# A change to a kernel

A Trainium2 kernel in raw Bass. Each change is traced through the code before it is run; then its result is given, and at the end why.

## The inputs

From the reference program:

~~~python
kernel_name = 'mk_metaformer_d1_conv_nhwc768_r2_e43b19'
~~~

The reference program's inputs, by name, type and shape:

~~~text
x: float32 [4, 32, 32, 384]
L0_conv_in_proj_w: float32 [384, 384]
L0_conv_conv_w: float32 [192, 1, 3, 3]
L0_conv_conv_b: float32 [192]
L0_conv_x_proj_w: float32 [4, 56, 192]
L0_conv_dt_projs_w: float32 [4, 192, 24]
L0_conv_dt_projs_b: float32 [4, 192]
L0_conv_A_logs: float32 [768, 16]
L0_conv_Ds: float32 [768]
L0_conv_out_norm_g: float32 [192]
L0_conv_out_norm_b: float32 [192]
L0_conv_out_proj_w: float32 [384, 192]
L0_ffn_Wg: float32 [8, 384]
L0_ffn_bg: float32 [8]
L0_ffn_W1: float32 [8, 469, 384]
L0_ffn_W2: float32 [8, 469, 384]
L0_ffn_W3: float32 [8, 384, 469]
~~~

## The kernel

This version passes the check below. Parts that the changes do not touch are left out, as marked.

~~~python
from contextlib import ExitStack
import concourse.bass as bass
from concourse import mybir
F32 = mybir.dt.float32
BF16 = mybir.dt.bfloat16
I32 = mybir.dt.int32
U32 = mybir.dt.uint32
ALU = mybir.AluOpType
ACT = mybir.ActivationFunctionType
AX_X = mybir.AxisListType.X
P = 128
NB, HH, WW, DM = 4, 32, 32, 384
L = HH * WW
DI, NS, R, ND = 192, 16, 24, 4
PAIRS = NB // 2
CG = 3
KC = DM // P
TT = L // P
HALF = 512
NE, F = 8, 469
FC = 4
TOK = NB * L
TILES = TOK // P
NT = TILES + NE
PW = WW + 2
# ... lines 26 to 32 stand in the diff
MEAN, RSTD = DM, DM + 1
MAX_LOG = 80.5
F_LAST = F - (FC - 1) * P
def build(nc, x, w_in, conv_w, conv_b, w_xd, w_dt, bias_row, a_log, d_skip, ln_g, ln_b, w_out,
          w_gate, b_gate, w1, w2, w3, sel, ident_d, half_ones, tri_d, out):
    ctx = ExitStack()
    with ctx:
# ... lines 40 to 43 left out
        def sems(*ns):
            return [sem(n) for n in ns]
        z_dram = nc.dram_tensor("z_dram", [P, CG * L], F32, kind="Internal").ap()
        bc_dram = nc.dram_tensor("bc_dram", [ND, 4 * NS, L], F32, kind="Internal").ap()
        step_dram = nc.dram_tensor("step_dram", [ND, 2, P, CG * L], F32, kind="Internal").ap()
        t_dram = nc.dram_tensor("t_dram", [TOK, ROW], F32, kind="Internal").ap()
        ident = sb("ident", [P, P])
# ... lines 51 to 66 left out
        ARENA = 51640
        arena = sb("arena", [P, ARENA])
        top = [0]
        def carve(n):
            at = top[0]
            top[0] += n
            assert top[0] <= ARENA, top[0]
            return arena[:, at:at + n]
        GL = CG * L
        g3 = lambda ap: ap.rearrange("p (j l) -> p j l", j=CG)
        xin = [carve(GL).rearrange("p (t c) -> p t c", t=TT) for _ in range(2)]
        ring_at = top[0]
        X3 = [carve(CG * HALF).rearrange("p (j l) -> p j l", j=CG) for _ in range(IN_ARENA)]
        xd = [carve(L) for _ in range(2)]
        bc_at = top[0]
        Bs = [carve(HALF) for _ in range(B_RING)]
        Cs = [carve(HALF) for _ in range(C_RING)]
# ... lines 84 to 88 left out
        steps = [[carve(CG * HALF).rearrange("p (j l) -> p j l", j=CG) for _ in range(2)] for _ in range(2)]
        top[0] = post_at + 2 * TT * ROW + L
# ... lines 91 to 94 left out
        A = carve(ND * CG * NS).rearrange("p (k j n) -> p k j n", k=ND, j=CG)
        wout = carve(2 * DM).rearrange("p (c m) -> p c m", c=2)
        cw = carve(CG * 9).rearrange("p (j t) -> p j t", j=CG)
        cb = carve(CG)
        brow = carve(1)
        dsk = carve(ND * CG).rearrange("p (k j) -> p k j", k=ND)
# ... lines 101 to 106 stand in the diff
        delta3, du3 = ([g3(t) for t in ts_] for ts_ in (delta, du))
        xc3, y3 = g3(xc), g3(y)
        yT3 = delta3[0]
        xnT = [arena[:, ring_at + b * GL:ring_at + (b + 1) * GL].rearrange("p (k l) -> p k l", k=KC)
               for b in range(2)]
        pad_at = ring_at + 2 * GL
        padf = arena[:, pad_at:pad_at + CG * PW * PW]
# ... lines 114 to 116 left out
        tap = [arena[:, taps_at + i * L:taps_at + (i + 1) * L] for i in range(2)]
        win = du[0][:, 0:KC * DM].rearrange("p (k m) -> p k m", k=KC)
        zs = arena[:, taps_at + 2 * L:taps_at + 2 * L + GL]
        zs3 = g3(zs)
# ... lines 121 to 126 stand in the diff
        wdt = y[:, CG * ND * P:2 * CG * ND * P].rearrange("p (k j m) -> p k j m", k=ND, j=CG)
        top[0] = post_at
        trow = carve(2 * TT * ROW).rearrange("p (t c) -> p t c", t=2 * TT)
        row_of = trow.rearrange("p (t b) c -> p t b c", b=2)
# ... lines 131 to 136 left out
        tn = [arena[:, xc_at + i * DM:xc_at + (i + 1) * DM] for i in range(4)]
        tnT = [arena[:, xc_at + (4 + i) * DM:xc_at + (5 + i) * DM].rearrange("p (k m) -> p k m", k=KC)
# ... lines 139 to 174 left out
        xsT = [carve(KC * P).rearrange("p (k m) -> p k m", k=KC) for _ in range(2)]
        act1 = [carve(F) for _ in range(2)]
        hid = [carve(F) for _ in range(2)]
        hidT = [carve(FC * P).rearrange("p (k m) -> p k m", k=FC) for _ in range(2)]
        yo = [carve(DM) for _ in range(2)]
# ... lines 180 to 182 left out
        psum = ctx.enter_context(nc.psum_tensor("psum", [P, 8, HALF], F32))
        bank = [psum[:, i, :] for i in range(8)]
        Yps, dups, dA = psum[:, 0:CG, :], psum[:, CG:2 * CG, :], [bank[6], bank[7]]
        V3 = [psum[:, 2 + 2 * j:4 + 2 * j, :].rearrange("p h n -> p (h n)") for j in range(CG)]
        s_const, s_setup, s_vset, s_alog = sems("const_loaded", "setup_done", "dve_setup", "a_log_clamped")
        s_x = sems("x_loaded_0", "x_loaded_1")
        s_var, s_std, s_xn, s_xTps, s_xT, s_win, s_proj, s_xh, s_z, s_zst, s_pad, s_conv, s_xc, s_xcr = sems(
# ... lines 190 to 192 left out
        (s_wprep, s_xdps, s_xd, s_vps, s_abs, s_e, s_ln, s_u, s_vread, s_relu, s_delta,
         s_delta_v, s_du) = sems(
# ... lines 195 to 198 left out
        s_b = [sem(f"b_loaded_{u}") for u in range(B_RING)]
        s_c = [sem(f"c_loaded_{u}") for u in range(C_RING)]
        s_dst = sems("delta_stored_0", "delta_stored_1")
        s_dust = sems("du_stored_0", "du_stored_1")
        s_steps = sems("step_loaded_0", "step_loaded_1")
# ... lines 204 to 209 stand in the diff
        s_xr = sems("x_again_0", "x_again_1")
        s_ops, s_t, s_tv, s_ts, s_cols, s_tn, s_tTps, s_tT, s_gps, s_gate, s_tst = sems(
            "out_in_psum", "t_ready", "t_var_ready", "t_std_ready", "row_columns", "tn_ready",
            "tnT_in_psum", "tnT_ready", "gate_in_psum", "gate_ready", "t_stored")
        s_prod, s_taps, s_vch, s_ach, s_iota = sems(
            "tap_product", "taps_summed", "dve_chain", "act_chain", "iotas_ready")
        s_wl, s_hot, s_cum, s_slot, s_tile, s_num, s_sorted, s_first = sems(
# ... lines 217 to 219 left out
        s_yst = sems("y_tile_stored_0", "y_tile_stored_1")
        s_gap, s_xnn, s_eTps, s_eT, s_h, s_sil, s_hid, s_hTps, s_hT, s_yps, s_yo = sems(
# ... lines 222 to 224 left out
        BY_POOL = CG - 1
        ORDER = (0, BY_POOL, 1)
        GROUPS = 2 * TT // 4
        STEPS = ND * 2 * NS
# ... lines 229 to 237 stand in the diff
        @block.sync
        def _(sp):
# ... lines 240 to 246 stand in the diff
            sp.dma_start(win, w_in).then_inc(s_win, 16)
            for dst, src in ((mean_w[:, :], half_ones), (tri[:, :], tri_d), (A, a_log),
                             (cw, conv_w), (cb, conv_b), (brow, bias_row), (dsk, d_skip), (lng, ln_g),
                             (lnb, ln_b), (wout, w_out), (wg[:, :, :], w_gate),
                             (bg[:, :], b_gate.partition_broadcast(P))):
                sp.dma_start(dst, src).then_inc(s_const, 16)
            for p in range(PAIRS):
# ... lines 254 to 270 left out
                def load_steps(g):
                    kk, _, half, _, _ = place(g * NS)
                    count = 16 * (2 * p + kk // 2 + 1)
                    sp.wait_ge(s_dst[kk % 2], count)
                    sp.wait_ge(s_dust[kk % 2], count)
                    for q in range(2):
                        src = g3(step_dram[kk, q])[:, :, half * HALF:(half + 1) * HALF]
                        sp.dma_start(steps[g % 2][q], src).then_inc(s_steps[g % 2], 16)
                def load_rows(s, to, row, loaded):
                    kk, _, half, n, _ = place(s)
                    for b in range(2):
# ... lines 282 to 292 stand in the diff
                        sp.wait_ge(s_hc, c - C_RING + 1)
                    load_rows(s, Cs[c % C_RING], 2 * NS, s_c[c % C_RING])
                for i in range(ND):
                    sp.wait_ge(s_xd, 2 * (ND * p + i + 1))
                    sp.dma_start(bc_dram[PREP[i]], xd[i % 2][64:128, :]).then_inc(s_bcst[i], 16)
                    if i:
                        store_steps(i - 1)
                    if i == 2:
                        load_steps(0)
# ... lines 302 to 309 stand in the diff
                for s in range(STEPS):
                    kk, g, _, n, first = place(s)
                    if n == 0 and first and kk + 1 < ND:
                        sp.wait_ge(s_bcst[kk + 1], 16 * (p + 1))
# ... lines 314 to 329 stand in the diff
                x_again(0)
                x_again(1)
                if p + 1 == PAIRS:
                    sp.wait_ge(s_var2, 2 * PAIRS)
                    for k in range(KC):
                        sp.dma_start(W1[:, k, :], w1[k]).then_inc(s_wl, 16)
                for g in range(GROUPS):
                    sp.wait_ge(s_cols, GROUPS * p + g + 1)
                    for b in range(2):
                        at = (2 * p + b) * L + 2 * g * P
                        sp.dma_start(t_dram[at:at + 2 * P, :].rearrange("(t q) c -> q t c", q=P),
                                     row_of[:, 2 * g:2 * g + 2, b, :]).then_inc(s_tst, 16)
                    if p + 1 == PAIRS and g < KC:
                        sp.dma_start(W2[:, g, :], w2[g]).then_inc(s_wl, 16)
            sp.wait_ge(s_ops, 16 * PAIRS)
# ... lines 345 to 348 left out
        def _(g):
# ... lines 350 to 354 left out
            for p in range(PAIRS):
                if p:
                    g.wait_ge(s_xfree, STEPS * p)
                    g.memset(padf, 0.0).then_inc(s_pad, 1)
                for t in range(1, 9):
# ... lines 360 to 362 left out
                    g.tensor_tensor(acc3[:, BY_POOL, :], acc3[:, BY_POOL, :], tap[t % 2], ALU.add).then_inc(s_taps, 1)
                for i, kk in enumerate(PREP):
                    if i >= 2:
                        g.wait_ge(s_dust[i % 2], 16 * (2 * p + 1))
                    for j in range(CG):
                        n, d = CG * (ND * p + i) + j + 1, delta3[i % 2][:, j, :]
                        if i < ND - 1:
                            done = CG * ((ND - 1) * p + i) + j + 1
                            g.wait_ge(s_relu, n)
                            g.wait_ge(s_ln, n)
                            g.tensor_tensor(d, d, g3(ln_e)[:, j, :], ALU.add).then_inc(s_delta, 1)
                            g.wait_ge(s_delta, done)
                        else:
                            g.wait_ge(s_delta_v, CG * p + j + 1)
                        g.tensor_tensor(du3[i % 2][:, j, :], d, (xc3 if kk < 2 else xcT3)[:, j, :], ALU.mult)\
                         .then_inc(s_du, 1)
                def input_of(s):
# ... lines 380 to 397 stand in the diff
                        g.wait_ge(s_state, states_before(c + 1))
                    x = X3[c % RING]
                    g.tensor_tensor(x, x, Cs[c % C_RING][:, None, :].to_broadcast([P, CG, HALF]), ALU.mult)\
                     .then_inc(s_hc, 1)
                g.wait_ge(s_zld, 16 * (p + 1))
                for h in range(2):
                    cs = slice(h * HALF, (h + 1) * HALF)
                    g.wait_ge(s_yg, 2 * CG * p + CG * h + 1)
                    for b in range(2):
                        src = slice(64 * b, 64 * b + 64)
                        ins = g.tensor_tensor(yz3[0:64, b, cs], y3[src, 0, cs], g3(z2)[src, 0, cs], ALU.mult)
                    ins.then_inc(s_yzp, 1)
            g.wait_ge(s_ops, 16 * PAIRS)
# ... lines 411 to 414 left out
            g.iota(block_no, [[2 * TT, PAIRS], [1, TT], [TT, 2]], base=0, channel_multiplier=0, **small_ok)\
# ... lines 416 to 418 left out
            g.tensor_tensor(number_of[:, :, 0, :], in_tile, block_no[:, :, None].to_broadcast([P, TILES, NT]),
                            ALU.mult).then_inc(s_num, 1)
            g.wait_ge(s_tst, 16 * 2 * GROUPS * PAIRS)
            g.wait_ge(s_first, 1)
            def load_rows(k, rows):
                g.indirect_dma_start(xs[k], None, t_dram, bass.IndirectOffsetOnAxis(rows, 0)).then_inc(s_xs[k], 16)
            for k in range(4):
                load_rows(k, first_rows[:, k:k + 1])
            def store_rows(n, k, more):
                g.wait_ge(s_gap, n + 1)
                g.wait_ge(s_yo, n + 1)
                g.tensor_tensor(gap[:, k:k + 1], one[:, :], one[:, :], ALU.mult).then_inc(s_gap, 1)
# ... lines 431 to 442 left out
        def _(a):
            count = [0]
            def own(ins):
                count[0] += 1
                ins.then_inc(s_ach, 1)
                a.wait_ge(s_ach, count[0])
            def norm_std(p, b):
                cols = slice(b * TT, (b + 1) * TT)
                a.wait_ge(s_var, 2 * p + b + 1)
                a.activation(rstd_in[:, cols], rstd_in[:, cols], ACT.Sqrt).then_inc(s_std, 1)
            for p in range(PAIRS):
# ... lines 454 to 463 left out
                def xh_out(q):
                    j, h = ORDER[q // 2], q % 2
                    a.wait_ge(s_proj, p * 12 + q + 1)
                    a.activation(pad[:, j, 1 + 16 * h:17 + 16 * h, 1:1 + WW],
                                 bank[2 + q].rearrange("p (h w) -> p h w", w=WW), ACT.Copy).then_inc(s_xh, 1)
                def z_out(q):
                    a.wait_ge(s_proj, p * 12 + 6 + q + 1)
                    j, h = q // 2, q % 2
                    a.activation(zs3[:, j, h * HALF:(h + 1) * HALF], bank[2 + q], ACT.Silu).then_inc(s_z, 1)
                def product(t):
                    src = pad[:, BY_POOL, t // 3:t // 3 + HH, t % 3:t % 3 + WW]
                    if t == 0:
                        a.wait_ge(s_xh, p * 6 + 4)
                        a.activation(acc3[:, BY_POOL, :].rearrange("p (h w) -> p h w", w=WW), src, ACT.Identity,
                                     bias=cb[:, BY_POOL:BY_POOL + 1], scale=cw[:, BY_POOL, 0:1]).then_inc(s_prod, 1)
# ... lines 479 to 481 left out
                    a.activation(tap[t % 2].rearrange("p (h w) -> p h w", w=WW), src, ACT.Copy,
                                 scale=cw[:, BY_POOL, t:t + 1]).then_inc(s_prod, 1)
# ... lines 484 to 512 left out
                if p == 0:
                    a.wait_ge(s_alog, 1)
                    own(a.activation(A, A, ACT.Exp))
                    own(a.mul(A, A, -1.0))
                def xd_out(i):
                    c = ND * p + i
                    if i >= 2:
                        a.wait_ge(s_vps, CG * (c - 1))
                        a.wait_ge(s_bcst[i - 2], 16 * (p + 1))
                    for h in range(2):
# ... lines 523 to 528 stand in the diff
                for i in range(ND):
                    c, par = ND * p + i, i % 2
                    E3 = g3(E[par])
                    if i >= 2:
                        a.wait_ge(s_relu, CG * (c - 1))
# ... lines 534 to 546 stand in the diff
                        if i:
                            a.wait_ge(s_relu, n - CG)
# ... lines 549 to 562 stand in the diff
                                 scale=A[:, KORDER[kk], j, n:n + 1]).then_inc(s_dA, 1)
                def keep_state(s):
                    kk, _, _, n, _ = place(s)
                    c = STEPS * p + s
                    at = 0 if KORDER[kk] >= 2 else HALF - 1
                    a.wait_ge(s_scan, CG * (c + 1))
                    a.activation(state[:, n, :], X3[c % RING][:, :, at], ACT.Copy).then_inc(s_state, 1)
                def y_out(g):
                    kk, _, half, _, _ = place(g * NS)
                    cs, rows = slice(half * HALF, (half + 1) * HALF), slice(16 * half, 16 * half + 16)
                    a.wait_ge(s_xfree, STEPS * p + (g + 1) * NS)
                    if kk % 2 == 0:
                        a.activation((yT3 if kk else y3)[:, :, cs], Yps, ACT.Copy).then_inc(s_yev, 1)
                        return
                    for j in range(CG):
                        to = (y3 if kk == 3 else yT3)[:, j, :].rearrange("p (v u) -> p u v", v=WW)[:, rows, :]
                        ins = a.activation(to, Yps[:, j, :].rearrange("p (u v) -> p u v", v=WW), ACT.Copy)
# ... lines 580 to 598 stand in the diff
                    a.wait_ge(s_yc, 2 * p + h + 1)
                    a.activation(sq3[:, :, cs], y3[:, :, cs], ACT.Square).then_inc(s_sq, 1)
                for h in range(2):
# ... lines 602 to 616 stand in the diff
                            n = 16 * p + q
                            a.wait_ge(s_tTps, n + 1)
                            if q >= 2:
                                a.wait_ge(s_gps, n - 1)
                            a.activation(tnT[q % 2], bank[q % 2][:, 0:KC * P].rearrange("p (k m) -> p k m", k=KC),
                                         ACT.Copy).then_inc(s_tT, 1)
# ... lines 623 to 625 left out
            def xsT_out(n, u):
                a.wait_ge(s_eTps, n + 1)
                a.activation(xsT[u], bank[0][:, 0:KC * P].rearrange("p (k m) -> p k m", k=KC), ACT.Copy)\
# ... lines 629 to 643 left out
        def _(v):
            count = [0]
            def own(ins):
                count[0] += 1
                ins.then_inc(s_vch, 1)
                v.wait_ge(s_vch, count[0])
            v.memset(eps5[:, :], 1e-5)
            v.memset(one[:, :], 1.0).then_inc(s_vset, 1)
            def norm_stats(p, b):
                rows = range(b * TT, (b + 1) * TT)
                v.wait_ge(s_x[b], 16 * (p + 1))
                for q in rows:
                    ins = v.bn_stats(small_in[:, q, :], xin[b][:, q - b * TT, :])
                own(ins)
                for q in rows:
                    ins = v.bn_aggr(mv_in[:, q, :], small_in[:, q, :])
                own(ins)
                v.tensor_scalar(rstd_in[:, b * TT:(b + 1) * TT], mv_in[:, b * TT:(b + 1) * TT, 1], 1e-6, None,
                                ALU.add).then_inc(s_var, 1)
            def norm_rows(p, b):
                cols = slice(b * TT, (b + 1) * TT)
                v.wait_ge(s_std, 2 * p + b + 1)
                own(v.reciprocal(rstd_in[:, cols], rstd_in[:, cols]))
                for t in range(TT):
                    q = b * TT + t
                    v.tensor_scalar(xin[b][:, t, :], xin[b][:, t, :], mv_in[:, q, 0:1], rstd_in[:, q:q + 1],
                                    ALU.subtract, ALU.mult).then_inc(s_xn, 1)
            for p in range(PAIRS):
# ... lines 672 to 675 left out
                if p == 0:
                    v.wait_ge(s_const, 16 * N_CONST)
                    v.tensor_scalar(A, A, MAX_LOG, None, ALU.min).then_inc(s_alog, 1)
# ... lines 679 to 696 left out
                for i in range(ND):
# ... lines 698 to 705 left out
                    for j in range(CG):
                        v.wait_ge(s_u, CG * c + j + 1)
                        u3, e3 = g3(one_e)[:, j, :], g3(E[par])[:, j, :]
                        own(v.scalar_tensor_tensor(u3, u3, -1.0, e3, ALU.add, ALU.subtract))
                        d = delta3[par][:, j, :]
                        v.tensor_tensor(d, d, u3, ALU.subtract).then_inc(s_relu, 1)
                        if i == ND - 1:
                            v.wait_ge(s_relu, CG * c + j + 1)
                            v.wait_ge(s_ln, CG * c + j + 1)
                            v.tensor_tensor(d, d, g3(ln_e)[:, j, :], ALU.add).then_inc(s_delta_v, 1)
                v.wait_ge(s_ln, CG * ND * (p + 1))
                v.wait_ge(s_delta_v, CG * (p + 1))
                v.wait_ge(s_delta, CG * (ND - 1) * (p + 1))
                v.wait_ge(s_relu, CG * ND * (p + 1))
                v.wait_ge(s_du, CG * ND * (p + 1))
                def input_of(s):
# ... lines 722 to 753 stand in the diff
                    v.tensor_tensor(y3[:, :, cs], y3[:, :, cs],
                                    bank[h][:, None, :].to_broadcast([P, CG, HALF]), ALU.subtract)\
                     .then_inc(s_yc, 1)
                def scale(h):
                    cs = slice(h * HALF, (h + 1) * HALF)
                    v.wait_ge(s_std2, 2 * p + h + 1)
                    own(v.reciprocal(std[:, cs], std[:, cs]))
                    v.wait_ge(s_sq, 2 * p + h + 1)
                    v.tensor_tensor(y3[:, :, cs], y3[:, :, cs], std[:, None, cs].to_broadcast([P, CG, HALF]),
                                    ALU.mult).then_inc(s_yn, 1)
                def times_z(h):
                    cs = slice(h * HALF, (h + 1) * HALF)
                    v.wait_ge(s_yg, 2 * CG * p + CG * h + 2)
                    for b in range(2):
                        src = slice(64 * b, 64 * b + 64)
                        v.tensor_tensor(yz3[64:128, b, cs], y3[src, 1, cs], g3(z2)[src, 1, cs], ALU.mult)
                    v.wait_ge(s_yg, 2 * CG * p + CG * h + 3)
                    v.tensor_tensor(yz3[:, 2, cs], y3[:, 2, cs], g3(z2)[:, 2, cs], ALU.mult).then_inc(s_yz, 1)
                scale(0)
                scale(1)
# ... lines 774 to 779 stand in the diff
                v.wait_ge(s_yzp, 2 * (p + 1))
                for g in range(GROUPS):
                    rows, cols = range(4 * g, 4 * g + 4), slice(4 * g, 4 * g + 4)
                    for q in rows:
                        v.wait_ge(s_ops, 16 * p + q + 1)
                        v.tensor_tensor(trow[:, q, 0:DM], bank[4 + q % 4][:, 0:DM], trow[:, q, 0:DM], ALU.add)\
# ... lines 786 to 793 left out
                    v.tensor_scalar(rstd[:, cols], mv[:, cols, 1], 1e-5, None, ALU.add).then_inc(s_tv, 1)
                    v.wait_ge(s_ts, GROUPS * p + g + 1)
                    own(v.reciprocal(rstd[:, cols], rstd[:, cols]))
                    for q in rows:
                        if q >= 4:
                            v.wait_ge(s_tTps, 16 * p + q - 3)
                        v.tensor_scalar(tn[q % 4], trow[:, q, 0:DM], mv[:, q, 0:1], rstd[:, q:q + 1],
                                        ALU.subtract, ALU.mult).then_inc(s_tn, 1)
                    v.tensor_copy(trow[:, cols, MEAN], mv[:, cols, 0])
                    v.tensor_copy(trow[:, cols, RSTD], rstd[:, cols]).then_inc(s_cols, 1)
                    if p + 1 < PAIRS:
# ... lines 805 to 807 left out
                v.tensor_tensor(gate[:, p * 2 * TT:(p + 1) * 2 * TT, :],
                                bank[2][:, 0:2 * TT * NE].rearrange("p (t e) -> p t e", e=NE),
                                bg[:, None, :].to_broadcast([P, 2 * TT, NE]), ALU.add).then_inc(s_gate, 1)
            v.wait_ge(s_gate, PAIRS)
# ... lines 812 to 818 left out
            v.tensor_tensor(hot, bc(rev), best[:, :, None].to_broadcast(E3), ALU.is_equal).then_inc(s_hot, 1)
# ... lines 820 to 841 left out
            v.tensor_tensor(in_tile, iota_n[:, None, :].to_broadcast([P, TILES, NT]),
                            tile_f[:, :, None].to_broadcast([P, TILES, NT]), ALU.is_equal).then_inc(s_tile, 1)
            v.tensor_tensor(in_place, iota_m[:, None, :].to_broadcast([P, TILES, P]),
                            place_f[:, :, None].to_broadcast([P, TILES, P]), ALU.is_equal).then_inc(s_num, 1)
            v.wait_ge(s_tile, 1)
            v.tensor_scalar(number_of[:, :, 1, :], in_tile, lane[:, :], None, ALU.mult).then_inc(s_num, 1)
# ... lines 848 to 856 left out
            v.tensor_scalar(first_rows[:, :], number1[:, 0:4], -1.0, 0.0, ALU.add, ALU.max).then_inc(s_first, 1)
# ... lines 858 to 861 left out
            def norm(n, k, f):
# ... lines 863 to 865 left out
                v.tensor_scalar(xn[k % 2], xs[k][:, 0:DM], xs[k][:, MEAN:MEAN + 1], xs[k][:, RSTD:RSTD + 1],
                                ALU.subtract, ALU.mult).then_inc(s_xnn, 1)
            def gated(n, k):
# ... lines 869 to 871 left out
                v.tensor_tensor(hid[u], act1[u], bank[3 + u][:, 0:F], ALU.mult).then_inc(s_hid, 1)
# ... lines 873 to 879 left out
            def y_out(n, k, stored):
# ... lines 881 to 884 left out
                at = slice(n, n + 1) if isinstance(n, int) else bass.ds(n, 1)
                v.tensor_scalar(move[:, k:k + 1, :], moves[:, at, :], 0.0, None, ALU.add)
                v.tensor_tensor(yo[u], bank[6 + u][:, 0:DM], xs[k][:, 0:DM], ALU.add).then_inc(s_yo, 1)
# ... lines 888 to 908 left out
        def _(pe):
# ... lines 910 to 912 left out
            for p in range(PAIRS):
                if p:
                    pe.wait_ge(s_tT, 16 * p)
                for b in range(2):
                    for k in range(KC):
                        for h in range(2):
                            q = (b * KC + k) * 2 + h
                            pe.wait_ge(s_xn, p * 16 + b * TT + 4 * h + 4)
                            if q >= 2:
                                pe.wait_ge(s_xT, p * 12 + q - 1)
                            for t in range(4):
                                ins = pe.transpose(bank[q % 2][:, t * P:(t + 1) * P],
                                                   xin[b][:, h * 4 + t, k * P:(k + 1) * P], ident[:, :])
                            ins.then_inc(s_xTps, 1)
                pe.wait_ge(s_xT, p * 12 + 12)
                pe.wait_ge(s_win, p * 16 + 16)
                if p:
                    pe.wait_ge(s_gate, p)
                for g in range(12):
# ... lines 932 to 936 left out
                    for k in range(KC):
                        for b in range(2):
                            ins = pe.matmul(bank[2 + g % 6][64 * b:64 * b + 64, :],
                                            win[:, k, j * 64:(j + 1) * 64],
                                            xnT[b][:, k, h * HALF:(h + 1) * HALF], start=(k == 0), stop=(k == KC - 1))
                    ins.then_inc(s_proj, 1)
                pe.wait_ge(s_wprep, 32 * (p + 1))
                def xd_rows(i):
                    kk, c = PREP[i], ND * p + i
# ... lines 946 to 951 stand in the diff
                                pe.wait_ge(s_xcr if kk < 2 else s_xc, CG * p + w + 1)
# ... lines 953 to 964 stand in the diff
                            pe.wait_ge(s_vread, CG * (c - 1) + j + 1)
                        for h in range(2):
# ... lines 967 to 974 stand in the diff
                    if p or g:
                        pe.wait_ge(s_yev, GROUPS_OF_PAIR * p + g)
                    for j in range(CG):
                        lhs, src = (skipw[:, j, :], xc3) if kk == 0 else (ident[:, :], y3 if kk == 1 else yT3)
                        pe.matmul(bank[j], lhs, src[:, j, cs], start=True, stop=False, skip_group_check=True)
# ... lines 980 to 985 stand in the diff
                        ins = pe.matmul(bank[j], ident[:, :], X3[c % RING][:, j, :],
                                        start=False, stop=(n == NS - 1), skip_group_check=True)
                    ins.then_inc(s_xfree, 1)
# ... lines 989 to 996 stand in the diff
                        ins = pe.matmul(bank[h], mean_w[:, :], y3[:, j, h * HALF:(h + 1) * HALF],
                                        start=(j == 0), stop=(j == CG - 1))
                    ins.then_inc(s_mean, 1)
                for h in range(2):
                    pe.wait_ge(s_sq, 2 * p + h + 1)
                    for j in range(CG):
                        ins = pe.matmul(bank[2 + h], mean_w[:, :], sq3[:, j, h * HALF:(h + 1) * HALF],
                                        start=(j == 0), stop=(j == CG - 1))
                    ins.then_inc(s_var2, 1)
                def project(q):
# ... lines 1007 to 1009 left out
                    tokens = slice(q // 2 * P, (q // 2 + 1) * P)
# ... lines 1011 to 1013 left out
                    for b in range(2):
                        half = slice(64 * b, 64 * b + 64)
                        pe.matmul(bank[4 + (q + b) % 4][:, 0:DM], yz3[half, 2, tokens], wout[half, 1, :],
                                  start=False, stop=True).then_inc(s_ops, 1)
                def rows_to_channels(q):
# ... lines 1019 to 1021 left out
                    for k in range(KC):
                        ins = pe.transpose(bank[q % 2][:, k * P:(k + 1) * P], tn[q % 4][:, k * P:(k + 1) * P],
                                           ident[:, :])
# ... lines 1025 to 1056 left out
            def fetch_expert(n, u):
                at = expert_i[0:1, n:n + 1] if isinstance(n, int) else expert_i[0:1, bass.ds(n, 1)]
# ... lines 1059 to 1117 left out
def kernel(**inputs):
# ... lines 1119 to 1128 left out
    w_in = np.ascontiguousarray(a["conv_in_proj_w"].T.reshape(KC, P, 2 * DI).transpose(1, 0, 2))
# ... lines 1130 to 1157 left out
    arrays = dict(
        x=np.ascontiguousarray(a["x"].reshape(NB, L, DM)),
        w_in=w_in,
# ... lines 1161 to 1185 left out
~~~

## The check

Each version is built for the chip and then run in the instruction-level simulator with its race detector on. The run must end, and the outputs must be finite and agree with the reference within bounds. A version can fail by a data race, a semaphore race, a deadlock, NaN or inf, wrong values, a read of memory that it has not written, or a refusal by the build. The simulator fills memory that was never written with NaN and refuses most reads of bytes that still belong to an earlier tile. The race detector takes semaphore waits and drains, with what follows from them, as order. Queue order serves between TensorE's matmuls and transposes, except in the row-tile case below; on another engine it does not order a compute instruction's write after an earlier compute instruction's read, whatever the distance. It also counts as data races, when nothing orders them, two engines on one PSUM bank and 32-partition quadrant, reads included; two matmuls from different row tiles of one tiling mode into one bank and quadrant; and two Pool instructions in which different Q7 cores both read or both write the same 16 partitions, the cores being counted from each operand's start partition. A wait on an engine's compute instruction covers its earlier compute instructions. Most reads of SBUF or PSUM bytes last written under another tensor's name are refused, padding included.

## Change 1, to the kernel above

~~~diff
--- before.py
+++ after.py
@@ -26,7 +26,14 @@
 IN_ARENA = 5
 RING, B_RING, C_RING = 7, 4, 6
 GROUPS_OF_PAIR = 4 * 2
-BY_GPSIMD = (1, 4, 7, 10, 13)
+MAKER = "PDADPDADPDADPDAA"
+BY_SCALAR = (2, 6, 10, 14, 15)
+LAST_D = 13
+SCALED = {15: ((2, 0, 3),), 0: ((2, 3, 8),), 3: ((6, 0, 3),), 4: ((6, 3, 8),), 6: ((10, 0, 5),),
+          8: ((10, 5, 8), (14, 0, 2)), 10: ((14, 2, 7),), 11: ((14, 7, 8),), 12: ((15, 0, 5),), 13: ((15, 5, 8),)}
+LAG = 3
+B_AHEAD = 5
+LB = HALF // P
 KORDER = (0, 2, 1, 3)
 PREP = (0, 1, 2, 3)
 ROW = DM + 2
@@ -101,6 +108,7 @@
         lng = carve(CG)
         lnb = carve(CG)
         skipw = carve(CG * P).rearrange("p (j m) -> p j m", j=CG)
+        BT = carve(ND * TT * 2 * len(BY_SCALAR)).rearrange("p (k t b n) -> p k t b n", k=ND, t=TT, b=2)
         state = carve(NS * CG).rearrange("p (n j) -> p n j", n=NS)
         X3 += [xcT[:, i * CG * HALF:(i + 1) * CG * HALF].rearrange("p (j l) -> p j l", j=CG)
                for i in range(RING - IN_ARENA)]
@@ -121,6 +129,10 @@
         assert taps_at + 2 * L + GL <= bc_at + (B_RING + C_RING) * HALF
         xcT3 = g3(xcT)
         E = [arena[:, b * GL:(b + 1) * GL] for b in range(2)]
+        duT = arena[:, 0:CG * HALF]
+        scaled = [arena[:, (1 + u) * CG * HALF:(2 + u) * CG * HALF] for u in range(2)]
+        blocks = lambda ap: ap.rearrange("p (j t b c) -> p j t b c", j=CG, t=LB, b=2)
+        dAs = [arena[:, 3 * CG * HALF + j * HALF:3 * CG * HALF + (j + 1) * HALF] for j in range(CG)]
         one_e = arena[:, ring_at:ring_at + GL]
         ln_e = arena[:, ring_at + GL:ring_at + 2 * GL]
         wxd = y[:, 0:CG * ND * P].rearrange("p (k j m) -> p k j m", k=ND, j=CG)
@@ -204,6 +216,9 @@
         s_dups, s_dA, s_dbv, s_dbp, s_scan, s_state, s_hc, s_xfree, s_yev, s_skipw = sems(
             "du_in_psum", "dA_ready", "input_of_dve", "input_of_pool", "scan_done", "state_kept", "hc_ready",
             "x_slot_free", "y_taken", "skip_weights")
+        s_btps, s_bt, s_duTps, s_duT, s_scaled, s_dAs, s_inT = sems(
+            "b_columns_in_psum", "b_columns_ready", "duT_in_psum", "duT_ready", "scaled_ready",
+            "dA_in_sbuf", "input_in_psum")
         s_mean, s_yc, s_sq, s_var2, s_std2, s_yn, s_yg, s_zld, s_yz, s_yzp = sems(
             "mean_in_psum", "yc_ready", "sq_ready", "var_in_psum",
             "std2_ready", "yn_ready", "yg_ready", "z_loaded", "yz_ready", "yz_of_pool_ready")
@@ -229,9 +244,10 @@
         def place(s):
             kk, first = s // (2 * NS), (s // NS) % 2 == 0
             return kk, s // NS, int(first == (KORDER[kk] >= 2)), s % NS, first
-        def inputs_before(c, by_pool):
-            of_pool = c // NS * len(BY_GPSIMD) + sum(n < c % NS for n in BY_GPSIMD)
-            return of_pool if by_pool else c - of_pool
+        def inputs_before(c, maker):
+            return c // NS * MAKER.count(maker) + MAKER[:c % NS].count(maker)
+        def rows_before(c):
+            return c - inputs_before(c, "A")
         def states_before(c):
             return c // (2 * NS) * NS + min(c % (2 * NS), NS)
         block = ctx.enter_context(nc.Block())
@@ -240,7 +256,6 @@
             def load_x(p):
                 for b in range(2):
                     sp.dma_start(xin[b], x[2 * p + b].rearrange("(t q) c -> q t c", q=P)).then_inc(s_x[b], 16)
-                sp.dma_start(win, w_in).then_inc(s_win, 16)
             sp.dma_start(xin[0], x[0].rearrange("(t q) c -> q t c", q=P)).then_inc(s_x[0], 16)
             sp.dma_start(ident[:, :], ident_d).then_inc(s_const, 16)
             sp.dma_start(xin[1], x[1].rearrange("(t q) c -> q t c", q=P)).then_inc(s_x[1], 16)
@@ -282,11 +297,13 @@
                         src = bc_dram[kk, row + NS * b + n, half * HALF:(half + 1) * HALF]
                         sp.dma_start(to[64 * b:64 * b + 64, :], src.partition_broadcast(64)).then_inc(loaded, 16)
                 def load_b(s):
-                    c = STEPS * p + s
-                    if s >= B_RING:
-                        by_pool = (s - B_RING) % NS in BY_GPSIMD
-                        sp.wait_ge(s_dbp if by_pool else s_dbv, inputs_before(c - B_RING + 1, by_pool))
-                    load_rows(s, Bs[c % B_RING], 0, s_b[c % B_RING])
+                    r = rows_before(STEPS * p + s)
+                    before = [q for q in range(s) if MAKER[q % NS] != "A"]
+                    if len(before) >= B_RING:
+                        q = before[-B_RING]
+                        maker = MAKER[q % NS]
+                        sp.wait_ge(s_dbp if maker == "P" else s_dbv, inputs_before(STEPS * p + q + 1, maker))
+                    load_rows(s, Bs[r % B_RING], 0, s_b[r % B_RING])
                 def load_c(s):
                     c = STEPS * p + s
                     if s >= C_RING:
@@ -302,8 +319,9 @@
                         load_steps(1)
                         sp.wait_ge(s_bcst[0], 16 * (p + 1))
                         sp.wait_ge(s_zst, 16 * (p + 1))
-                        for s in range(B_RING):
-                            load_b(s)
+                        for s in range(B_AHEAD):
+                            if MAKER[s] != "A":
+                                load_b(s)
                         for s in range(C_RING):
                             load_c(s)
                 store_steps(ND - 1)
@@ -314,16 +332,18 @@
                     if n == 2 and 0 < g < GROUPS_OF_PAIR - 1:
                         sp.wait_ge(s_scan, CG * (STEPS * p + g * NS))
                         load_steps(g + 1)
-                    if s + B_RING < STEPS:
-                        load_b(s + B_RING)
+                    if s + B_AHEAD < STEPS and MAKER[(s + B_AHEAD) % NS] != "A":
+                        load_b(s + B_AHEAD)
                     if s + C_RING < STEPS:
                         load_c(s + C_RING)
                     if s == 2 * NS:
                         sp.wait_ge(s_xfree, STEPS * p + NS + 1)
                         sp.dma_start(z2, z_dram).then_inc(s_zld, 16)
                     if s == 4 * NS and p + 1 < PAIRS:
-                        load_x(p + 1)
+                        sp.dma_start(win, w_in).then_inc(s_win, 16)
                 sp.wait_ge(s_scan, CG * STEPS * (p + 1))
+                if p + 1 < PAIRS:
+                    load_x(p + 1)
                 def x_again(b):
                     sp.dma_start(row_of[:, :, b, 0:DM],
                                  x[2 * p + b].rearrange("(t q) c -> q t c", q=P)).then_inc(s_xr[b], 16)
@@ -380,18 +400,19 @@
                     _, gr, _, n, _ = place(s)
                     c = STEPS * p + s
                     g.wait_ge(s_steps[gr % 2], 32 * (GROUPS_OF_PAIR // 2 * p + gr // 2 + 1))
-                    g.wait_ge(s_b[c % B_RING], 32 * (c // B_RING + 1))
+                    r = rows_before(c)
+                    g.wait_ge(s_b[r % B_RING], 32 * (r // B_RING + 1))
                     if c >= RING:
                         g.wait_ge(s_xfree, c - RING + 1)
-                    g.tensor_tensor(X3[c % RING], steps[gr % 2][1], Bs[c % B_RING][:, None, :].to_broadcast([P, CG, HALF]),
+                    g.tensor_tensor(X3[c % RING], steps[gr % 2][1], Bs[r % B_RING][:, None, :].to_broadcast([P, CG, HALF]),
                                     ALU.mult).then_inc(s_dbp, 1)
                 for s in range(STEPS):
                     kk, _, _, n, first = place(s)
                     c = STEPS * p + s
-                    if s + 2 < STEPS and (s + 2) % NS in BY_GPSIMD:
+                    if s == 0:
+                        input_of(0)
+                    if s + 2 < STEPS and MAKER[(s + 2) % NS] == "P":
                         input_of(s + 2)
-                    if s == 0 and 1 in BY_GPSIMD:
-                        input_of(1)
                     g.wait_ge(s_c[c % C_RING], 32 * (c // C_RING + 1))
                     g.wait_ge(s_scan, CG * (c + 1))
                     if first:
@@ -523,6 +544,11 @@
                         cs = slice(h * HALF, (h + 1) * HALF)
                         a.wait_ge(s_xdps, 2 * c + h + 1)
                         a.activation(xd[i % 2][:, cs], bank[h], ACT.Identity, bias=brow).then_inc(s_xd, 1)
+                def b_columns(i):
+                    c, cols = ND * p + i, bank[0].rearrange("p (t b n) -> p t b n", t=TT, b=4)[:, :, 0:2, :]
+                    a.wait_ge(s_btps, c + 1)
+                    a.activation(BT[:, PREP[i], :, :, 0:4], cols[:, :, :, 2:15:4], ACT.Copy)
+                    a.activation(BT[:, PREP[i], :, :, 4], cols[:, :, :, 15], ACT.Copy).then_inc(s_bt, 1)
                 if p:
                     a.wait_ge(s_tst, 16 * 2 * GROUPS)
                 xd_out(0)
@@ -534,13 +560,13 @@
                     for j in range(CG):
                         a.wait_ge(s_vps, CG * c + j + 1)
                         a.activation(E3[:, j, :], V3[j], ACT.Abs).then_inc(s_abs, 1)
-                    if 0 < i < ND - 1:
-                        xd_out(i + 1)
+                    if i < ND - 1:
+                        b_columns(i)
                     for j in range(CG):
                         a.wait_ge(s_abs, CG * c + j + 1)
                         a.activation(E3[:, j, :], E3[:, j, :], ACT.Exp, scale=-1.0).then_inc(s_e, 1)
-                    if i == 0:
-                        xd_out(1)
+                    if i < ND - 1:
+                        xd_out(i + 1)
                     for j in range(CG):
                         n = CG * c + j + 1
                         a.wait_ge(s_e, n)
@@ -549,14 +575,39 @@
                             a.wait_ge(s_delta, CG * ((ND - 1) * p + i - 1) + j + 1)
                         a.activation(g3(one_e)[:, j, :], E3[:, j, :], ACT.Identity, bias=one[:, :]).then_inc(s_u, 1)
                         a.activation(g3(ln_e)[:, j, :], E3[:, j, :], ACT.Ln, bias=one[:, :]).then_inc(s_ln, 1)
+                b_columns(ND - 1)
+                def duT_out(g):
+                    a.wait_ge(s_duTps, GROUPS_OF_PAIR * p + g + 1)
+                    a.wait_ge(s_scaled, 2 * LB * inputs_before(STEPS * p + g * NS, "A"))
+                    a.activation(duT.rearrange("p (j l) -> p j l", j=CG), dups, ACT.Copy).then_inc(s_duT, 1)
+                def scale_duT(s, first, last):
+                    kk, g, half, n, _ = place(s)
+                    c = STEPS * p + s
+                    index = inputs_before(c, "A")
+                    a.wait_ge(s_duT, GROUPS_OF_PAIR * p + g + 1)
+                    a.wait_ge(s_bt, ND * (p + 1))
+                    if index >= 2:
+                        a.wait_ge(s_inT, CG * (index - 1))
+                    for t in range(first, last):
+                        k, b = t // 2, t % 2
+                        a.activation(blocks(scaled[index % 2])[:, :, k, b, :], blocks(duT)[:, :, k, b, :], ACT.Copy,
+                                     scale=BT[:, kk, LB * half + k, b, BY_SCALAR.index(n):BY_SCALAR.index(n) + 1])\
+                         .then_inc(s_scaled, 1)
                 def du_to_psum(g):
                     a.wait_ge(s_steps[g % 2], 32 * (GROUPS_OF_PAIR // 2 * p + g // 2 + 1))
-                    if p or g:
-                        a.wait_ge(s_dbv, inputs_before(STEPS * p + g * NS, False))
+                    a.wait_ge(s_duT, GROUPS_OF_PAIR * p + g + 1)
                     a.activation(dups, steps[g % 2][1], ACT.Copy).then_inc(s_dups, 1)
                 def exp(s, j):
                     kk, g, _, n, _ = place(s)
-                    e = CG * (STEPS * p + s) + j
+                    c = STEPS * p + s
+                    e = CG * c + j
+                    if MAKER[n] == "A":
+                        if inputs_before(c, "A"):
+                            last = max(q for q in range(c) if MAKER[q % NS] == "A")
+                            a.wait_ge(s_scan, CG * last + j + 1)
+                        a.activation(dAs[j], steps[g % 2][0][:, j, :], ACT.Exp,
+                                     scale=A[:, KORDER[kk], j, n:n + 1]).then_inc(s_dAs, 1)
+                        return
                     if e >= 2:
                         a.wait_ge(s_scan, e - 1)
                     a.activation(dA[e % 2], steps[g % 2][0][:, j, :], ACT.Exp,
@@ -580,19 +631,28 @@
                     ins.then_inc(s_yev, 1)
                 a.wait_ge(s_vread, CG * ND * (p + 1))
                 a.wait_ge(s_dst[0], 16 * (2 * p + 2))
+                a.wait_ge(s_relu, CG * ND * (p + 1))
                 for s in range(STEPS):
                     kk, g, _, n, first = place(s)
-                    if s == 0:
-                        du_to_psum(0)
+                    todo = [(g * NS + m if m > n else (g + 1) * NS + m, f, l) for m, f, l in SCALED.get(n, ())]
                     if n == NS - 1 and g + 1 < GROUPS_OF_PAIR:
                         du_to_psum(g + 1)
                     exp(s, 0)
                     exp(s, 1)
+                    if s == 0:
+                        duT_out(0)
+                        du_to_psum(0)
+                        scale_duT(BY_SCALAR[0], 0, 3)
                     if s and place(s - 1)[4]:
                         keep_state(s - 1)
                     exp(s, 2)
                     if n == 2 and g:
                         y_out(g - 1)
+                    for m, f, l in todo:
+                        if m < STEPS:
+                            scale_duT(m, f, l)
+                    if n == NS - 2 and g + 1 < GROUPS_OF_PAIR:
+                        duT_out(g + 1)
                 y_out(GROUPS_OF_PAIR - 1)
                 for h in range(2):
                     cs = slice(h * HALF, (h + 1) * HALF)
@@ -602,15 +662,15 @@
                     a.wait_ge(s_var2, 2 * p + h + 1)
                     a.activation(std[:, h * HALF:(h + 1) * HALF], bank[2 + h], ACT.Sqrt, bias=eps5[:, :])\
                      .then_inc(s_std2, 1)
+                for h in range(2):
+                    cs = slice(h * HALF, (h + 1) * HALF)
+                    a.wait_ge(s_yn, 2 * p + h + 1)
+                    for j in range(CG):
+                        a.activation(y3[:, j, cs], y3[:, j, cs], ACT.Identity, bias=lnb[:, j:j + 1],
+                                     scale=lng[:, j:j + 1]).then_inc(s_yg, 1)
                 if p + 1 < PAIRS:
                     for b in range(2):
                         norm_std(p + 1, b)
-                for h in range(2):
-                    cs = slice(h * HALF, (h + 1) * HALF)
-                    a.wait_ge(s_yn, 2 * p + h + 1)
-                    for j in range(CG):
-                        a.activation(y3[:, j, cs], y3[:, j, cs], ACT.Identity, bias=lnb[:, j:j + 1],
-                                     scale=lng[:, j:j + 1]).then_inc(s_yg, 1)
                 for g in range(GROUPS + 1):
                     if g:
                         for q in range(4 * g - 4, 4 * g):
@@ -722,32 +782,39 @@
                     _, g, _, _, _ = place(s)
                     c = STEPS * p + s
                     v.wait_ge(s_dups, GROUPS_OF_PAIR * p + g + 1)
-                    v.wait_ge(s_b[c % B_RING], 32 * (c // B_RING + 1))
+                    r = rows_before(c)
+                    v.wait_ge(s_b[r % B_RING], 32 * (r // B_RING + 1))
                     if c >= RING:
                         v.wait_ge(s_xfree, c - RING + 1)
-                    v.tensor_tensor(X3[c % RING], dups, Bs[c % B_RING][:, None, :].to_broadcast([P, CG, HALF]),
+                    v.tensor_tensor(X3[c % RING], dups, Bs[r % B_RING][:, None, :].to_broadcast([P, CG, HALF]),
                                     ALU.mult).then_inc(s_dbv, 1)
                 def scans(s):
                     kk, _, _, n, first = place(s)
                     c, way = STEPS * p + s, -1 if KORDER[kk] >= 2 else 1
-                    by_pool = n in BY_GPSIMD
-                    v.wait_ge(s_dbp if by_pool else s_dbv, inputs_before(c + 1, by_pool))
+                    maker = MAKER[n]
+                    if maker == "A":
+                        if c >= RING:
+                            v.wait_ge(s_xfree, c - RING + 1)
+                    else:
+                        v.wait_ge(s_dbp if maker == "P" else s_dbv, inputs_before(c + 1, maker))
                     if not first:
                         v.wait_ge(s_state, states_before(c - NS + 1))
                     for j in range(CG):
-                        x = X3[c % RING][:, j, ::way]
-                        v.wait_ge(s_dA, CG * c + j + 1)
-                        v.tensor_tensor_scan(x, dA[(CG * c + j) % 2][:, ::way], x,
-                                             0.0 if first else state[:, n, j:j + 1], ALU.mult, ALU.add)\
-                         .then_inc(s_scan, 1)
-                input_of(0)
+                        x, ring = X3[c % RING][:, j, ::way], dA[(CG * c + j) % 2][:, ::way]
+                        if maker == "A":
+                            count = CG * inputs_before(c, "A") + j + 1
+                            v.wait_ge(s_dAs, count)
+                            v.wait_ge(s_inT, count)
+                            decay, given = dAs[j][:, ::way], ring
+                        else:
+                            v.wait_ge(s_dA, CG * rows_before(c) + j + 1)
+                            decay, given = ring, x
+                        v.tensor_tensor_scan(x, decay, given, 0.0 if first else state[:, n, j:j + 1],
+                                             ALU.mult, ALU.add).then_inc(s_scan, 1)
                 for s in range(STEPS):
-                    if s + 1 < STEPS and (s + 1) % NS not in BY_GPSIMD:
+                    if s + 1 < STEPS and MAKER[(s + 1) % NS] == "D":
                         input_of(s + 1)
                     scans(s)
-                if p + 1 < PAIRS:
-                    norm_stats(p + 1, 0)
-                    norm_stats(p + 1, 1)
                 for h in range(2):
                     cs = slice(h * HALF, (h + 1) * HALF)
                     v.wait_ge(s_mean, 2 * p + h + 1)
@@ -774,6 +841,9 @@
                 v.wait_ge(s_zld, 16 * (p + 1))
                 times_z(0)
                 times_z(1)
+                if p + 1 < PAIRS:
+                    norm_stats(p + 1, 0)
+                    norm_stats(p + 1, 1)
                 for b in range(2):
                     v.wait_ge(s_xr[b], 16 * (p + 1))
                 v.wait_ge(s_yz, 2 * (p + 1))
@@ -946,6 +1016,7 @@
                     src = xc3 if kk < 2 else xcT3
                     if i:
                         pe.wait_ge(s_xd, 2 * c)
+                        pe.wait_ge(s_bt, c)
                     for h in range(2):
                         for w, j in enumerate(ORDER):
                             if h == 0:
@@ -953,12 +1024,17 @@
                             ins = pe.matmul(bank[h], wxd[:, KORDER[kk], j, :], src[:, j, h * HALF:(h + 1) * HALF],
                                             start=(w == 0), stop=(w == CG - 1))
                         ins.then_inc(s_xdps, 1)
+                def b_columns(i):
+                    c = ND * p + i
+                    pe.wait_ge(s_xd, 2 * c + 2)
+                    for q in range(TT):
+                        ins = pe.transpose(bank[0][:, q * 64:(q + 1) * 64], xd[i % 2][64:128, q * P:(q + 1) * P],
+                                           ident[64:128, 64:128])
+                    ins.then_inc(s_btps, 1)
                 xd_rows(0)
                 pe.wait_ge(s_z, 6 * (p + 1))
                 for i in range(ND):
                     c = ND * p + i
-                    if 0 < i < ND - 1:
-                        xd_rows(i + 1)
                     pe.wait_ge(s_xd, 2 * c + 2)
                     for j in range(CG):
                         if i:
@@ -967,8 +1043,9 @@
                             ins = pe.matmul(bank[2 + 2 * j + h], wdt[0:64, KORDER[PREP[i]], j, :],
                                             xd[i % 2][0:64, h * HALF:(h + 1) * HALF], start=True, stop=True)
                         ins.then_inc(s_vps, 1)
-                    if i == 0:
-                        xd_rows(1)
+                    b_columns(i)
+                    if i < ND - 1:
+                        xd_rows(i + 1)
                 def open_sums(s):
                     kk, g, half, _, _ = place(s)
                     cs = slice(half * HALF, (half + 1) * HALF)
@@ -980,6 +1057,8 @@
                 def add_up(s):
                     n, c = s % NS, STEPS * p + s
                     if n == 0:
+                        if s == 0:
+                            pe.wait_ge(s_bt, ND * (p + 1))
                         open_sums(s)
                     pe.wait_ge(s_hc, c + 1)
                     for j in range(CG):
@@ -989,8 +1068,42 @@
                 pe.wait_ge(s_vread, CG * ND * (p + 1))
                 pe.wait_ge(s_xd, 2 * ND * (p + 1))
                 pe.wait_ge(s_skipw, 1)
+                def transpose_du(g):
+                    pe.wait_ge(s_steps[g % 2], 32 * (GROUPS_OF_PAIR // 2 * p + g // 2 + 1))
+                    if p or g:
+                        pe.wait_ge(s_dbv, inputs_before(STEPS * p + g * NS, "D"))
+                    for j in range(CG):
+                        for k in range(LB):
+                            ins = pe.transpose(dups[:, j, k * P:(k + 1) * P], steps[g % 2][1][:, j, k * P:(k + 1) * P],
+                                               ident[:, :])
+                    ins.then_inc(s_duTps, 1)
+                def transpose_input(s):
+                    c = STEPS * p + s
+                    index = inputs_before(c, "A")
+                    pe.wait_ge(s_scaled, 2 * LB * (index + 1))
+                    for j in range(CG):
+                        e = CG * c + j
+                        pe.wait_ge(s_scan, e - 1)
+                        for k in range(LB):
+                            at = (j * LB + k) * P
+                            ins = pe.transpose(dA[e % 2][:, k * P:(k + 1) * P], scaled[index % 2][:, at:at + P],
+                                               ident[:, :])
+                        ins.then_inc(s_inT, 1)
+                transpose_du(0)
+                added = 0
                 for s in range(STEPS):
-                    add_up(s)
+                    n, g = s % NS, s // NS
+                    if MAKER[n] == "A":
+                        transpose_input(s)
+                    if not (MAKER[n] == "A" and MAKER[(n + 1) % NS] == "A"):
+                        while added <= s - LAG:
+                            add_up(added)
+                            added += 1
+                    if n == LAST_D and g + 1 < GROUPS_OF_PAIR:
+                        transpose_du(g + 1)
+                while added < STEPS:
+                    add_up(added)
+                    added += 1
                 pe.wait_ge(s_yev, GROUPS_OF_PAIR * (p + 1))
                 for h in range(2):
                     for j in range(CG):
~~~

### Trace

1. The hunks, in order.
- Constants: `BY_GPSIMD` goes. `MAKER`, `BY_SCALAR`, `SCALED`, `LAG`, `B_AHEAD`, `LB` come in.
- `BT` is carved in the arena, 320 floats per partition.
- `duT`, `scaled` and `dAs` alias arena 0..6144, over `xin` and `E`.
- Seven semaphores are added, and `inputs_before` takes a maker.
- SP: `load_x` loses `win` and moves behind the last scan. B rows load only for P and D steps.
- Pool: `input_of` uses row slots and makes step 0.
- ACT: `b_columns`, `duT_out`, `scale_duT`; `exp` gains an "A" branch; the calls at s=0 are reordered; `norm_std` comes later.
- DVE: `scans` takes an input in PSUM for A steps; `norm_stats` comes later.
- PE: `b_columns`, `transpose_du`, `transpose_input`, lagged `add_up`.

2. Maker counts. "PDADPDADPDADPDAA" gives P at 0,4,8,12, D at 1,3,5,7,9,11,13 and A at 2,6,10,14,15. `BY_SCALAR` and `LAST_D = 13` agree. A group has 11 rows and a pair 88, and 88 % 4 = 0, so B slots keep their phase across pairs. `s_dA` rises only on P and D steps, and DVE waits `CG * rows_before(c) + j + 1`, which matches.

3. `SCALED` ranges. Step 2: 0..3 at n=15 and 3..8 at n=0. Step 6: 3..8 after 0..3. Step 10: 0..5, 5..8. Step 14: 0..2, 2..7, 7..8. Step 15: 0..5, 5..8. Each sums to 8 = `2 * LB`, and the steps are completed in index order, so `pe.wait` on `2 * LB * (index + 1)` means what it says. At s=0 the extra `scale_duT(BY_SCALAR[0], 0, 3)` supplies the first part; in the last group `m < STEPS` drops step 130. Slots: `s_inT >= CG * (index - 1)` covers the reader two A steps back.

4. Values. `duT` has l on partitions and (j, block, b, c) along the free dimension. `BT[:, kk, LB * half + k, b, i]` is B at that l, taken from bank 0 columns q*64 + 16*b + n, with n = 2:15:4 and 15. Transposing back gives channels on partitions. `xd` partitions 64..127 are also what `bc_dram` receives, so rows and columns agree. `ident[64:128, 64:128]` matches a 64-partition input, and the outputs fill 8*64 = 512 columns of one bank.

5. Does PE overwrite bank 0 too soon? `b_columns(i)` waits `s_xd >= 2c+2`, so ACT has read bank 0. `xd_rows(i+1)` waits `s_bt >= c+1`, and `open_sums(0)` follows `pe.wait_ge(s_bt, ND * (p + 1))`. The lower-half `wdt` matmuls write banks 2..7, so the two row tiles share no bank.

6. Does `transpose_du(0)` hit banks 3..5 while ACT's Abs still reads `V3`? PE waits `s_vread`. The DVE lines between are left out. ACT does not wait for DVE's read of that `V3` before that Abs on the same bank, and the passing version had no reader pair unordered on a bank, so DVE's read follows `s_abs`. For later groups `s_dbv` at inputs_before(..., "D") covers the DVE readers, `duT_out` waits `s_duTps`, and `du_to_psum` waits `s_duT`.

7. Aliases over `E`. ACT waits `s_relu >= CG * ND * (p + 1)` before the loop. The last Ln reads 5120..6144; `dAs[1]` and `dAs[2]` write there at s=2, after `exp` has waited `s_scan`, and DVE's first scan follows `v.wait_ge(s_ln, ...)`. `load_x(p + 1)` waits all scans, which cover the readers of `scaled`, `duT` and `dAs`.

8. dA banks at A steps. PE waits `s_scan >= e - 1` before writing bank e%2. The next `exp` into that bank waits the scan of e-2, and that scan waited `s_inT`.

9. Deadlock. At s=15 PE needs scan 14 j=1; scan 14 needs slot 14-6=8 frees, and `add_up` has reached 10 by s=13. `transpose_du(g+1)` at n=13 needs D input 13, issued before `scans(12)`. ACT's `duT_out(g+1)` at n=14 follows it. `norm_stats` after `times_z` needs `s_yg`, which ACT now issues before `norm_std`. No cycle appears.

10. Who orders the reads of `steps[...][0]` by `exp`? `exp` itself has no wait on `s_steps`. In the old loop `if s == 0: du_to_psum(0)` came before `exp(s, 0)`, and `du_to_psum` holds `a.wait_ge(s_steps[g % 2], ...)`. The new loop runs:
`exp(s, 0)`, `exp(s, 1)`, then `if s == 0: duT_out(0)`, `du_to_psum(0)`.
For p=0, s=0, j=0: e = 0, so `if e >= 2` is skipped, and the activation reads `steps[0][0][:, 0, :]`. For j=1, e = 1 is the same. ACT's preceding waits are `s_vread`, `s_dst[0] >= 32`, `s_relu` and, in `b_columns(3)`, `s_btps`.

11. Does one of these imply the load? `load_steps(0)` is a DMA issued by SP at i == 2, with increments to `s_steps[0]`. The printed waiters on that semaphore are PE's `transpose_du`, Pool's `input_of`, and ACT's `du_to_psum`. `s_btps` for i=3 is raised before `transpose_du(0)`; DVE's `s_relu` and `s_vread` belong to the softplus phase. `s_dst[0] >= 32` says the second delta store landed. SP issues that store after the load, but the Trainium skill's DMA page says completion is not FIFO per issuing engine and that only a DMA's own full semaphore count shows its data landed. So nothing orders the load's write of `steps[0][0]` before the read.

12. Other trips. For p=1, e = 384 waits `s_scan >= 383`, all from pair 0, so the new load is again uncovered. For g >= 0, `du_to_psum(g + 1)` at n=15 precedes the first exp of group g+1 and its wait covers both loads (32 per group). `exp(0, 2)` waits the first scan, whose input came from Pool's `input_of(0)` after `s_steps[0]`, so it is ordered. The hole is exactly exp(0,0) and exp(0,1) of each pair.

13. Arena space: `ARENA` stays 51640 and `BT` adds 320, but the sizes at lines 84 to 88 and 91 to 94 are left out, so the total cannot be formed.

14. Weighing. The ring counts, transposes and aliases close. The reordered start of ACT's loop leaves two reads of `steps[0][0]` unordered with the DMA that writes it. That holds on every schedule, although the load was issued much earlier and the data would probably have landed, so NaN or wrong values are less likely than the detector's report. The forecast is a data race between the step load and the first Exp. The remaining doubt is the arena total and how the detector orders DMAs of one queue.

Verdict before the run: it fails with a data race (chance of passing: 12 in 100).

### Result

The version passed the check. It also gave the right result on a Trainium2 chip.

## Why change 1 passed

A near version deadlocked:

~~~text
DeadlockException: Deadlock detected!
simulate(): machine quiescent with 19 timeline(s) still parked — deadlock:
  core 0 I-10490: parked on SemWait { wait: SyncWait { sync_type: semaphore, id: 164, ant_name: Some("b_columns_ready"), wait_mode: sem_ge_imm, wait_value: Some(2), wait_reg: None }, receive_overhead_ns: 12 }
  core 0 I-1584: parked on SemWait { wait: SyncWait { sync_type: semaphore, id: 129, ant_name: Some("relu_ready"), wait_mode: sem_ge_imm, wait_value: Some(4), wait_reg: None }, receive_overhead_ns: 8 }
[cut]
~~~

From that version to this one:

~~~diff
--- before.py
+++ after.py
@@ -561,13 +561,11 @@
                         a.wait_ge(s_vps, CG * c + j + 1)
                         a.activation(E3[:, j, :], V3[j], ACT.Abs).then_inc(s_abs, 1)
-                    if 0 < i < ND - 1:
+                    if i < ND - 1:
                         b_columns(i)
-                        xd_out(i + 1)
                     for j in range(CG):
                         a.wait_ge(s_abs, CG * c + j + 1)
                         a.activation(E3[:, j, :], E3[:, j, :], ACT.Exp, scale=-1.0).then_inc(s_e, 1)
-                    if i == 0:
-                        b_columns(0)
-                        xd_out(1)
+                    if i < ND - 1:
+                        xd_out(i + 1)
                     for j in range(CG):
                         n = CG * c + j + 1
@@ -606,5 +604,5 @@
                     if MAKER[n] == "A":
                         if inputs_before(c, "A"):
-                            last = c - 1 if MAKER[n - 1] == "A" else c - 4
+                            last = max(q for q in range(c) if MAKER[q % NS] == "A")
                             a.wait_ge(s_scan, CG * last + j + 1)
                         a.activation(dAs[j], steps[g % 2][0][:, j, :], ACT.Exp,
@@ -1038,7 +1036,4 @@
                 for i in range(ND):
                     c = ND * p + i
-                    if 0 < i < ND - 1:
-                        b_columns(i)
-                        xd_rows(i + 1)
                     pe.wait_ge(s_xd, 2 * c + 2)
                     for j in range(CG):
@@ -1049,8 +1044,7 @@
                                             xd[i % 2][0:64, h * HALF:(h + 1) * HALF], start=True, stop=True)
                         ins.then_inc(s_vps, 1)
-                    if i == 0:
-                        b_columns(0)
-                        xd_rows(1)
-                b_columns(ND - 1)
+                    b_columns(i)
+                    if i < ND - 1:
+                        xd_rows(i + 1)
                 def open_sums(s):
                     kk, g, half, _, _ = place(s)
~~~

The easiest place to break is the softplus phase, where bank 0 passes between `xd_rows` and `b_columns`. `xd_rows(i+1)` waits `pe.wait_ge(s_bt, c)`, and ACT reaches `b_columns(i)` only after `a.wait_ge(s_vps, CG * c + j + 1)`. So PE must issue the `wdt` matmuls of i before `xd_rows(i + 1)`.

The passing version does this: matmuls with `s_vps`, then `b_columns(i)`, then `if i < ND - 1: xd_rows(i + 1)`. ACT mirrors it with Abs, `b_columns(i)`, Exp, `xd_out(i + 1)`.

The near version ran `b_columns(1)` and `xd_rows(2)` before the matmuls of i=1. PE then waited for `b_columns_ready` 2, while ACT waited for the `s_vps` of i=1. The message prints that value 2. The wait on `relu_ready` 4 is likely Pool's `g.wait_ge(s_relu, n)` at i=1, j=0, a follower of the cycle.

The reads of `steps[0][0]` are ordered too. `a.wait_ge(s_dst[0], 16 * (2 * p + 2))` needs the store of delta 2, which SP issues after `load_steps(0)`. The Trainium skill's DMA page says the increment lands only after every earlier write from that SDMA engine. With 128 partitions both DMAs likely use all 16 engines. The body of `store_steps` is left out, and how the detector models this is inferred.

The trace in hindsight. Step 11 went wrong. It had the deciding fact, "SP issues that store after the load", and dismissed it with "completion is not FIFO per issuing engine". The DMA page's example is a later k = 1 DMA against an earlier k = 16 one. Here both transfers span 128 partitions, and the increment of each engine is a strongly ordered write behind that engine's earlier writes, so `s_dst[0]` at 32 likely covers the load. The printed shapes and SP's order, `load_steps(0)` at i == 2 and `store_steps(i - 1)` at i == 3, would have pointed to it. Step 12 repeats the error for p=1, where 64 covers the new load in the same way, and step 14 rests on it.

Step 9 tested deadlock in the scan loop but never walked the `s_vps`, `s_btps`, `s_bt` ring for i = 0 to 3. Step 5 quoted its waits only for bank 0. That ring is where the near version hung.

To carry over. When a wait on one DMA seems to leave an earlier DMA of the same queue uncovered, compare how many engines each uses before calling a race. When a handover is added between two engines, walk its waits for i = 1 against what each engine issues first.
